# A change to a kernel

A Trainium2 kernel in raw Bass. Each change is traced through the code before it is run; then its result is given, and at the end why.

## The inputs

From the reference program:

~~~python
kernel_name = 'mk_flamingo_gated_d4_seqx_r4_f0add8'
~~~

The reference program's inputs, by name, type and shape:

~~~text
x: float32 [8, 256, 256]
ctx_768: float32 [8, 77, 192]
mask_BxS_bf1: bool [8, 256]
mask_BxS2_bf1: bool [8, 77]
g_xattn: float32 [4]
g_ffn: float32 [4]
L0_xattn_Wq: float32 [256, 128]
L0_xattn_Wk: float32 [192, 128]
L0_xattn_Wv: float32 [192, 256]
L0_xattn_W_film_in: float32 [256, 512]
L0_xattn_b_film_in: float32 [512]
L0_xattn_W_film_out: float32 [256, 512]
L0_xattn_b_film_out: float32 [512]
L0_xattn_g_norm_in: float32 [256]
L0_xattn_b_norm_in: float32 [256]
L0_xattn_g_norm_out: float32 [256]
L0_xattn_b_norm_out: float32 [256]
L0_xattn_g_ffn: float32 [256]
L0_xattn_b_ffn: float32 [256]
L0_xattn_W1: float32 [256, 1024]
L0_xattn_b1: float32 [1024]
L0_xattn_W2: float32 [1024, 256]
L0_xattn_b2: float32 [256]
L0_xattn_log_dt: float32 [256]
L0_xattn_A_re: float32 [256, 64]
L0_xattn_A_im: float32 [256, 64]
L0_xattn_C_re: float32 [256, 64]
L0_xattn_C_im: float32 [256, 64]
L0_xattn_D_skip: float32 [256]
L0_xattn_mod_gate: float32 []
L0_ffn_w_router: float32 [256, 8]
L0_ffn_w1: float32 [8, 256, 1024]
L0_ffn_b1: float32 [8, 1024]
L0_ffn_w2: float32 [8, 1024, 256]
L0_ffn_b2: float32 [8, 256]
L1_xattn_w_q: float32 [256, 1024]
L1_xattn_w_k: float32 [192, 1024]
L1_xattn_w_v: float32 [192, 1024]
L1_xattn_w_out: float32 [1024, 256]
L1_xattn_b_out: float32 [256]
L1_ffn_W1: float32 [8, 256, 1024]
L1_ffn_b1: float32 [8, 1024]
L1_ffn_W2: float32 [8, 1024, 256]
L1_ffn_b2: float32 [8, 256]
L1_ffn_Wr: float32 [256, 8]
L1_ffn_br: float32 [8]
L2_xattn_Wq: float32 [256, 1024]
L2_xattn_Wk: float32 [192, 1024]
L2_xattn_Wv: float32 [192, 1024]
L2_xattn_Wout: float32 [1024, 256]
L2_xattn_bout: float32 [256]
L2_ffn_router_w: float32 [8, 256]
L2_ffn_gate_w: float32 [8, 704, 256]
L2_ffn_up_w: float32 [8, 704, 256]
L2_ffn_down_w: float32 [8, 256, 704]
L3_xattn_Wq: float32 [256, 512]
L3_xattn_Wk: float32 [192, 512]
L3_xattn_Wv: float32 [192, 512]
L3_xattn_Wo: float32 [512, 256]
L3_xattn_bo: float32 [256]
L3_ffn_Wg: float32 [16, 256]
L3_ffn_We_gate: float32 [16, 128, 256]
L3_ffn_We_up: float32 [16, 128, 256]
L3_ffn_We_down: float32 [16, 256, 128]
L3_ffn_Ws_gate: float32 [512, 256]
L3_ffn_Ws_up: float32 [512, 256]
L3_ffn_Ws_down: float32 [256, 512]
L3_ffn_Wsg: float32 [1, 256]
~~~

## The kernel

This version passes the check below. Parts that the changes do not touch are left out, as marked.

~~~python
import math
from contextlib import ExitStack
import concourse.bass as bass
from concourse import mybir
F32 = mybir.dt.float32
F16 = mybir.dt.float16
U32 = mybir.dt.uint32
U8 = mybir.dt.uint8
ALU = mybir.AluOpType
ACT = mybir.ActivationFunctionType
X = mybir.AxisListType.X
P = 128
B, S, D = 8, 256, 256
NT = B * S // P
KD = D // P
G, DV = 77, 192
KC, CP = 2, DV // 2
GA = B * G
EPS = 1e-5
WSCALE = 64.0
INV = 1.0 / WSCALE
NEG = -1.0e30
SLOT = 4096
PIECE = 2048
# ... lines 25 to 32 left out
KROW = 384
R_GIN, R_BIN, R_GF, R_BF, R_GOUT, R_BOUT = range(6)
R_FI, R_FO, NR_ = 6, 8, 10
# ... lines 36 to 41 left out
NRC = 48 + 34
J_X0, J_F0, J_X1, J_X2, J_X3, J_SH, J_E3 = 0, 1, 2, 4, 6, 7, 8
def build(nc, a, out):
    ctx = ExitStack()
    with ctx:
        def sb(name, shape, dt=F32):
            return ctx.enter_context(nc.sbuf_tensor(name, shape, dt))
        def sem(name):
            return ctx.enter_context(nc.semaphore(name))
        x = sb("x_resid", [P, NT, D])
        xT = sb("xT", [P, 2, KD, B * S], F16)
        raw = sb("w_raw", [P, 2, PIECE])
# ... lines 54 to 56 left out
        less = sb("less", [P, 8, 8])
        tok1 = sb("token_numbers", [P, NT])
        wsp = sb("w_split", [P, 2, 2, SLOT], F16)
        ctxs = sb("ctx_split", [CP, 2, KC, GA], F16)
# ... lines 61 to 66 stand in the diff
        cst = sb("consts", [P, NCST])
        ident, iota = cst[:, 0:P], cst[:, C_IOTA:C_IOTA + 16]
        sc = sb("scalars", [P, 17])
        tg = sb("tanh_gates", [P, 8])
        wgt = sb("expert_weights", [P, NT, 17])
        st6 = sb("bn_stats", [P, NT, 6])
        mean = sb("mean", [P, NT])
        rstd = sb("rstd", [P, NT])
        sm = sb("small", [P, 8, NT])
        xn = sb("xn", [P, 4, D])
# ... lines 77 to 79 left out
        tmk = sb("text_mask", [P, NT])
# ... lines 81 to 84 left out
        ps = ctx.enter_context(nc.psum_tensor("ps", [P, 8, 512], F32))
        kdram = nc.dram_tensor("s4_kernel", [D, KROW, 2], F16, kind="Internal").ap()
        xnd = nc.dram_tensor("normed_rows", [B * S, D], F32, kind="Internal").ap()
        xacc = nc.dram_tensor("residual_rows", [B * S + TROWS, D], F32, kind="Internal").ap()
        wd = [nc.dram_tensor(f"split_experts_{l}", [8, P, (N1[l] + N2[l]) // 2], F32, kind="Internal").ap() for l in range(3)]
        class Area:
            def __init__(self, at=0):
                self.at = at
            def f32(self, *dims):
                n = math.prod(dims)
                v = arena[:, self.at:self.at + n]
                self.at += n
                assert self.at <= ARENA, self.at
                return shaped(v, dims)
            def f16(self, *dims):
                n = math.prod(dims)
                v = arena[:, self.at:self.at + n // 2].bitcast(F16)
                self.at += n // 2
                assert self.at <= ARENA, self.at
                return shaped(v, dims)
        def shaped(v, dims):
            if len(dims) == 1:
                return v
            names = "abcde"[:len(dims)]
            return v.rearrange(f"p ({' '.join(names)}) -> p {' '.join(names)}",
                               **{n: d for n, d in zip(names, dims)})
# ... lines 111 to 126 left out
        def credit(name, n):
            s = sem(name)
            credits.append((s, n))
            return s
# ... lines 131 to 139 left out
        def mm3(out_ap, lhs, rhs, start, stop):
            pe.matmul(out_ap, lhs(0), rhs(0), start=start, stop=False)
            pe.matmul(out_ap, lhs(0), rhs(1), start=False, stop=False)
            return pe.matmul(out_ap, lhs(1), rhs(0), start=False, stop=stop)
# ... lines 144 to 148 left out
        def settled(eng):
            eng.reg_add(carrier[id(eng)], carrier[id(eng)], 1)
        def start_carrier(eng):
            eng.reg_mov(carrier[id(eng)], 0)
        class Norm:
# ... lines 154 to 156 left out
            xn, full, hi = sem("norm_tile_ready"), sem("norm_tile_transposed"), sem("norm_hi_ready")
# ... lines 158 to 183 left out
            def act_stats(self):
                act.wait_ge(self.var, self.rs + 1)
                act.activation(sm[:, 3], sm[:, 2], ACT.Sqrt, bias=eps_t[:, 0:1]).then_inc(self.std, 1)
# ... lines 187 to 189 left out
            def dve_low(self, i):
                for k in range(4):
                    t = 4 * i + k
                    dve.wait_ge(self.hi, self.rt + t + 1)
                    dve.tensor_tensor(xT[:, 1, :, bass.ds(t * P, P)], ps[:, k, 0:D].rearrange("p (c n) -> p c n", c=KD),
                                      xT[:, 0, :, bass.ds(t * P, P)], ALU.subtract).then_inc(self.free, 1)
            def dve_kept(self, i):
                for k in range(4):
                    self.normalise(self.keep[:, 4 * i + k, :], 4 * i + k).then_inc(self.xn, 1)
            def dve_tiles(self):
# ... lines 200 to 207 left out
                with dve.Fori(0, NT // 4) as i:
# ... lines 209 to 213 left out
                    for k in range(4):
                        dve.tensor_tensor(xn[:, k], xn[:, k], b, ALU.add).then_inc(self.xn, 1)
                    self.dve_low(i)
            def pe_tile(self, t, k, src):
                pe.wait_ge(self.xn, self.rt + t + 1)
# ... lines 219 to 235 left out
            def act_tiles(self):
                with act.Fori(0, NT // 4) as i:
                    for k in range(4):
# ... lines 239 to 241 left out
                        act.activation(xT[:, 0, :, bass.ds(t * P, P)], ps[:, k, 0:D].rearrange("p (c n) -> p c n", c=KD),
                                       ACT.Copy).then_inc(self.hi, 1)
# ... lines 244 to 261 left out
        class Route:
# ... lines 263 to 303 left out
            def tiles(self):
                layer, den = self.layer, self.den
# ... lines 306 to 397 left out
            def pe_part(self):
                if self.layer < 3:
                    pe.wait_ge(self.sel, self.layer + 1)
                    pe.matmul(ps[:, 5, 0:NT * 8], tri[:], self.h[:, :, 0:8], start=True, stop=True)
                    for t in range(NT - 1):
                        rest = NT - 1 - t
                        src = self.h[:, t:t + 1, 0:8].to_broadcast([P, rest, 8])
# ... lines 405 to 423 left out
            def act_part(self):
# ... lines 425 to 427 left out
                if self.layer < 3:
                    for t in range(NT):
                        if t % 4 == 0:
                            act.wait_ge(self.s_oh, 4 * self.layer + t // 4 + 1)
                        m = act.activation(self.oh_tok[:, 2 * t:2 * t + 2, :], self.oh_hi[:, 2 * t:2 * t + 2, :], ACT.Copy,
                                           scale=tok1[:, t:t + 1])
                        if t % 4 == 3:
                            m.then_inc(self.s_tk, 1)
            def dve_part(self):
# ... lines 437 to 448 left out
                m1 = self.mx[:, :, 0:1].to_broadcast([P, NT, ne])
                m2 = self.mx[:, :, 1:2].to_broadcast([P, NT, ne])
# ... lines 451 to 475 left out
                den = self.den[:]
# ... lines 477 to 508 left out
        NCH = B * S // TOK
# ... lines 510 to 740 left out
            def walk(self, fori, eng):
                NH = self.NH
                def body(i, k, last):
                    nxt = (i, 1) if k == 0 else (i + 1, 0)
                    for j in range(NH):
                        nx = j + self.LAG
                        if nx < NH:
                            eng.up(i, k, nx)
                        elif not last:
                            eng.up(*nxt, nx - NH)
                        eng.down(i, k, j)
                        if j == self.turn_at and not last:
                            eng.turn(*nxt)
                eng.turn(0, 0)
                for j in range(self.LAG):
                    eng.up(0, 0, j)
                eng.slot_weights()
                with fori(0, NTILE // 2) as i:
                    body(i, 0, False)
                    body(i, 1, False)
                body(NTILE // 2, 0, True)
# ... lines 762 to 1031 left out
            def walk(self, fori, eng):
                on_act = isinstance(eng, AttnACT)
                bodies, tail = (self.bodies_act, self.tail_act) if on_act else (self.bodies, self.tail)
                for e in self.first:
                    eng.event(*e, 0)
                for body in bodies[:self.h]:
                    for e in body:
                        eng.event(*e, 0)
                with fori(0, B - 1 - self.h) as i:
                    for e in bodies[self.h]:
                        eng.event(*e, i)
                for e in bodies[B - 1] + tail:
                    eng.event(*e, 0)
# ... lines 1045 to 1132 left out
        class AttnPE:
# ... lines 1134 to 1181 left out
            def pv(self, g, bk, k):
                A = self.A
                if A.merged:
                    at = 0 if k == "pvhalf" else S
                    for kc in range(5):
                        rows = A.kc[kc]
# ... lines 1188 to 1198 left out
        class AttnACT:
            def __init__(self, A):
                self.A = A
            def event(self, k, b, g, i):
# ... lines 1203 to 1210 left out
                elif k == "scores":
                    for t in range(2):
                        act.wait_ge(A.s_ar, 2 * T + t + 1)
                        if A.merged:
                            act.activation(A.pr[:, r, t, :].rearrange("p (a n) -> p a n", a=2),
                                           ps[:, 2 * t:2 * t + 2, 0:GA // 2], ACT.Exp,
                                           scale=-1.0, bias=A.mx[:, r, t, 0:1],
                                           accum_out=A.sm[:, r, t, 0:1])
                            act.drain().then_inc(A.s_ex, 1)
                        else:
                            for h in range(4):
                                m = act.activation(A.pr[:, r, t, h, :], ps[:, 2 * r + t, h * G:(h + 1) * G], ACT.Exp,
                                                   scale=-1.0, bias=A.mx[:, r, t, h:h + 1])
                            m.then_inc(A.s_ex, 1)
                elif k == "norm":
# ... lines 1226 to 1232 left out
                    else:
                        act.activation(A.heads(r, 0), A.pr[:, r, :, :, :], ACT.Copy).then_inc(A.s_hi, 2)
        class AttnDVE:
            def __init__(self, A):
                self.A = A
            def event(self, k, b, g, i):
                A = self.A
                T, r = b * A.G + g + i * A.G, g % 2
                if k in ("kv", "k", "v", "q", "pv"):
                    key = (k, b, g)
                    dve.wait_ge(A.s_ph, A.high[key] + A.sh * i + 1)
                    for view, dst, scale in A.entry(k, b, g, i)[1] if k != "pv" else [A.odrain(g)]:
# ... lines 1245 to 1250 left out
                elif k == "low":
                    if A.merged:
                        for t in range(2):
                            dve.wait_ge(A.s_hi, 2 * T + t + 1)
                            dve.scalar_tensor_tensor(A.hl[:, r, t, 1, 0:GA], A.pr[:, r, t, :], A.sm[:, r, t, 1:2],
                                                     A.hl[:, r, t, 0, 0:GA], ALU.mult, ALU.subtract).then_inc(A.s_lo, 1)
                    else:
                        dve.wait_ge(A.s_hi, 2 * T + 2)
                        dve.tensor_tensor(A.heads(r, 1), A.pr[:, r, :, :, :], A.heads(r, 0), ALU.subtract).then_inc(A.s_lo, 2)
# ... lines 1260 to 1264 left out
            def maxima(self, T, g, r):
                A = self.A
                for t in range(2):
                    dve.wait_ge(A.s_sf, 2 * T + t + 1)
                    if A.merged:
                        src = ps[:, 2 * t:2 * t + 2, 0:GA // 2]
                        dve.tensor_reduce(A.mx[:, r, t, 0:1], src, mybir.AxisListType.XY, ALU.min).then_inc(A.s_ar, 1)
                    else:
                        src = ps[:, 2 * r + t, 0:4 * G].rearrange("p (h k) -> p h k", h=4)
                        dve.tensor_reduce(A.mx[:, r, t, :], src, X, ALU.min).then_inc(A.s_ar, 1)
            def norm(self, T, r):
                A = self.A
                dve.wait_ge(A.s_ex, 2 * T + 2 + A.cex)
                if A.merged:
                    dve.reciprocal(A.sm[:, r, :, 1:2], A.sm[:, r, :, 0:1]).then_inc(A.s_p, 1)
# ... lines 1280 to 1287 left out
        class AttnSP:
            def __init__(self, A, sp):
                self.A, self.sp = A, sp
            def run(self, between):
                A, sp = self.A, self.sp
                for T in range(B * A.G):
# ... lines 1294 to 1300 left out
                    for t in range(2):
                        sp.wait_ge(A.s_lo, 2 * T + t + 1)
# ... lines 1303 to 1346 left out
        class KGen:
# ... lines 1348 to 1365 left out
            def act_part(self):
                n = [0]
                def step(dst, src, fn, **kw):
                    n[0] += 1
                    act.wait_ge(self.s_d, n[0])
                    act.activation(dst, src, fn, **kw)
                    act.drain().then_inc(self.s_a, 1)
# ... lines 1373 to 1500 left out
        L0 = Area()
        xtext = L0.f32(NT, D)
        u = L0.f16(2, NT, D)
        ystart = L0.at
# ... lines 1505 to 1511 stand in the diff
        class Attn0:
            def __init__(self):
                ar = Area(ystart)
                self.q = ar.f16(2, S)
                self.k = ar.f16(2, H0 * G)
                self.v = ar.f16(2, D)
                self.s = ar.f32(2, H0, G)
# ... lines 1519 to 1625 stand in the diff
                                  bcast(iota, 8), ALU.add)
                dve.tensor_tensor(less[:], bcast(iota[:, 0:8], 8), iota[:, 0:8].unsqueeze(2).to_broadcast([P, 8, 8]), ALU.is_lt)
                dve.tensor_scalar(tok1[:], cst[:, C_TOK:C_TOK + NT], 1.0, None, ALU.add)
                dve.wait_ge(s_rows, N_ROWS)
                dve.tensor_copy(self.mb[:].rearrange("p a b -> p (a b)"), mk8[:])
                dve.tensor_copy(tmk[:], tm8[:])
                dve.memset(self.k[:].rearrange("p a b -> p (a b)"), 0.0)
# ... lines 1633 to 1725 stand in the diff
                        g = TR * i + par
                        act.wait_ge(self.s_tfree, g + 1)
                        src = bass.AP(tensor=kdram.tensor, offset=g * (TG * KROW * 2),
                                      ap=[[2, P], [KROW * 2, TG], [1, 2 * S]])
                        act.dma_start(tz[:, par].rearrange("p d l c -> p d (l c)"), src).then_inc(self.s_t[par], 16)
            def pe_part(self):
                with pe.Fori(0, D // TG // TR) as i:
                    for par in range(TR):
                        g = TR * i + par
                        pe.wait_ge(self.s_t[par], 16 * (i + 1))
                        pe.wait_ge(self.s_yfree, g + 1)
                        for k in range(TG):
                            d = g * TG + k
                            o = ps[:, par, k * NT:(k + 1) * NT]
                            def uu(h, a0=0, st=1):
                                return u[:, h, a0::st, bass.ds(d, 1)].rearrange("p t o -> p (t o)")
                            mm3(o, lambda h: tz[:, par, k, 0:P, h], lambda h: uu(h), True, True)
                            for a_, b_ in ((0, 0), (0, 1), (1, 0)):
                                m = pe.matmul(o[:, 1::2], tz[:, par, k, P:2 * P, a_], uu(b_, 0, 2), start=False,
# ... lines 1745 to 1781 stand in the diff
        def finish_stage():
            n = stage[0]
            prog["dve"].append(lambda: barrier(dve, 2, n))
# ... lines 1785 to 1801 left out
        def load_rows():
            act.dma_start(rows[:], a["rows"].partition_broadcast(P)).then_inc(s_rows, 16)
# ... lines 1804 to 1917 left out
        def job_pieces(job, parts):
            r = []
            for n, (src, rows_, at) in enumerate(parts):
                w = src.shape[1]
                r.append(Piece(src, rows_, w, job=job, at=at, first=n == 0, last=n == len(parts) - 1).number)
            return r
# ... lines 1924 to 1927 left out
        def expert_pieces(name, layer, cuts):
# ... lines 1929 to 1934 left out
                if layer == 2:
                    r.append(Piece(a[name + "r"][e], 64, D, dram=wd[2][e][:, 4096:4096 + D]).number)
            pieces[r[-1]].last_of_group = True
# ... lines 1938 to 1944 stand in the diff
        STREAM += expert_pieces("we0", 0, full_cuts) + [e0]
        HOOKS[e0] = job_pieces(J_X1, halves("wx1")) + job_pieces(J_X1 + 1, halves("wx1c"))
        gates[len(pieces)] = n1.stage + 1
# ... lines 1948 to 1963 left out
        def sp_piece(sp):
            def load(n):
# ... lines 1966 to 1968 left out
                sp.dma_start(raw[0:p.rows, n % 2, 0:p.n], p.src).then_inc(s_raw[n % 2], 16)
# ... lines 1970 to 1977 left out
        def pool_piece(pool):
            def split(n):
# ... lines 1980 to 1989 left out
                at = p.at if p.dram is None else 0
                to = stg[:, p.staged % 2] if p.dram is not None else wsp[0:p.rows, p.job % 2]
                height = p.rows if p.dram is None else P
                if height > p.rows:
# ... lines 1994 to 1999 stand in the diff
                pool.drain()
                for c0, c1 in blocks:
                    pool.tensor_copy(to[:, 0, at + c0:at + c1], raw[0:height, n % 2, c0:c1])
# ... lines 2003 to 2008 left out
                    pool.drain().then_inc(s_w, 1)
            return split
        tmpw = wsp[:].rearrange("p a h n -> p (a h n)").bitcast(F32)
# ... lines 2012 to 2017 stand in the diff
        def _(sp):
            sp.dma_start(cst[:], a["cst"]).then_inc(s_const, 16)
            sp.dma_start(xT[:].rearrange("p a b c -> p (a b c)")[:, 0:8 * D].bitcast(F32), a["s4"]).then_inc(s_const, 16)
            sp.dma_start(LDT, a["ldt"].partition_broadcast(P)).then_inc(s_const, 16)
            sp.dma_start(sc[:], a["sc"].partition_broadcast(P)).then_inc(s_const, 16)
            sp.dma_start(mk8[:], a["cmask"].partition_broadcast(P)).then_inc(s_const, 16)
            sp.dma_start(tm8[:], a["tmask"]).then_inc(s_const, 16)
            sp.wait_ge(s_zero, 1)
# ... lines 2026 to 2031 stand in the diff
                sp.dma_start(b2r[r:r + 1, 17 * D:20 * D], a["brow"].rearrange("(a n) -> a n", a=1)).then_inc(s_tmp, 16)
            sp.dma_start(x[:], a["x"]).then_inc(s_x, 16)
            def biases():
# ... lines 2035 to 2069 left out
        def _(pool):
# ... lines 2071 to 2073 left out
                pool.memset(spare[:, col:col + 1], 0.0).then_inc(s, n)
            pool.memset(ones[:], 1.0)
            pool.memset(eps_t[:], EPS)
            pool.memset(b2s.rearrange("p a b -> p (a b)"), 0.0)
# ... lines 2078 to 2084 stand in the diff
                i.then_inc(s_pst, 1)
                pool.wait_ge(s_pst, n_step[0])
            ch = [ctxs[:, h].rearrange("p k n -> p (k n)") for h in range(2)]
            step(pool.tensor_copy(ch[0], ctxr))
# ... lines 2089 to 2093 left out
            for r in (0, 32):
                step(pool.tensor_scalar(b2r[r:r + 1], b2r[r:r + 1], WSCALE, 1.0, ALU.mult, ALU.mult))
                step(pool.tensor_copy(b2f[r:r + 1], b2r[r:r + 1]))
            step(pool.tensor_tensor(b2f[32:33], b2r[32:33], b2f[32:33], ALU.subtract))
# ... lines 2098 to 2103 stand in the diff
                    for n in BESIDE[step_]:
                        split(n)
                elif isinstance(step_, Sorted):
                    SortedPool(step_, pool).run(lambda t: t - 3 in HOOKS[step_] and split(HOOKS[step_][t - 3]))
# ... lines 2108 to 2110 left out
        def _(_pe):
# ... lines 2112 to 2115 left out
        def _(_act):
# ... lines 2117 to 2120 left out
        def _(_dve):
# ... lines 2122 to 2129 left out
    def kp(w, rows=P):
# ... lines 2131 to 2187 left out
~~~

## The check

Each version is built for the chip and then run in the instruction-level simulator with its race detector on. The run must end, and the outputs must be finite and agree with the reference within bounds. A version can fail by a data race, a semaphore race, a deadlock, NaN or inf, wrong values, a read of memory that it has not written, or a refusal by the build. The simulator fills memory that was never written with NaN and refuses most reads of bytes that still belong to an earlier tile.

## Change 1, to the kernel above

~~~diff
--- before.py
+++ after.py
@@ -61,6 +61,7 @@
         rws = sb("router_split", [P, 2, NRC], F16)
         b1c = sb("b1_cols", [P, 136])
         b2m = sb("b2_mlp_out", [33, 4, D], F16)
+        frow = sb("film_rows", [33, 4 * D], F16)
         ones = sb("ones16", [P, P], F16)
         tri = sb("tri16", [P, P], F16)
         rev = sb("rev16", [P, P], F16)
@@ -1505,7 +1506,9 @@
         y = L0.f32(NT, D)
         rows = L0.f32(NROW)
         TG, TR = 4, 4
+        tz0 = L0.at
         tz = L0.f16(TR, TG, S, 2)
+        f0s = L0.f32(NT, D)
         H0, DH0, KTOP = 4, 32, 32
         def row(n, w=D):
             return rows[:, n * D:n * D + w]
@@ -1519,107 +1522,128 @@
                 self.w = ar.f32(2, H0, G)
                 self.m1 = ar.f32(2, H0, 8)
                 self.m2 = ar.f32(2, H0, 8)
+                self.nm = ar.f32(2, H0)
                 self.den = ar.f32(2, H0)
                 self.am = ar.f32(2, G)
                 self.amT = ar.f16(2, S)
-                self.f = xn[:, 0:2, :].rearrange("p a b -> p (a b)")
-                self.xl = xn[:, 2, :]
-                self.uh = ar.f16(2, 2, D)
                 self.mb = ar.f32(B, G)
                 assert ar.at <= ystart + NT * D
+                ar = Area(tz0)
+                self.e = ar.f32(2, H0, G)
+                self.uh = ar.f16(2, 2, D)
+                assert ar.at <= tz0 + TR * TG * S
                 self.s_z = sem("a0_zero_ready")
                 self.s_f = sem("a0_pe_done")
                 self.s_hi = sem("a0_hi_done")
                 self.s_lo = sem("a0_dve_done")
-                self.s_arg = sem("a0_exp_arg")
+                self.s_arg = sem("a0_maximum_ready")
                 self.s_ex = sem("a0_exp_done")
                 self.s_ff = sem("a0_film_full")
                 self.s_fr = credit("a0_film_free", 2)
                 self.s_u = sem("a0_u_ready")
                 self.s_r = sem("a0_u_reversed")
-                self.s_uc = credit("a0_u_copied", 2)
+                self.s_uc = credit("a0_u_copied", 1)
             def w0(self, at, n, rows_=P):
                 return lambda h: wsp[0:rows_, J_X0 % 2, h, at:at + n]
+            def walk(self, fori, step):
+                step(-1, False, False, True)
+                step(0, False, True, True)
+                with fori(0, B - 2) as i:
+                    step(i + 1, True, True, True)
+                step(B - 1, True, True, False)
+                step(B, True, False, False)
             def pe_part(self):
                 pe.wait_ge(s_w, J_X0 + 1)
                 pe.wait_ge(self.s_z, 1)
-                self.walk(pe.Fori, self.pe_batch, self.pe_film)
-            def walk(self, fori, batch, film):
-                batch(0, None)
-                with fori(0, B - 1) as i:
-                    batch(i + 1, lambda t: film(i, t))
-                for t in range(2):
-                    film(B - 1, t)
-            def pe_batch(self, i, film):
-                def cx(k):
-                    return lambda h: ctxs[:, h, k, bass.ds(i * G, G)]
-                pe.wait_ge(self.s_fr, 2 * i + 2 if film is None else 2 * i)
-                pe.wait_ge(self.s_uc, 2 * i + 2 if film is None else 2 * i)
-                for k in range(KC):
-                    mm3(ps[:, 0, 0:G], self.w0(2304 + k * P, P, CP), cx(k), k == 0, k == KC - 1)
-                for k in range(KC):
-                    mm3(ps[0:G, 1, 0:D], cx(k), self.w0(2304 + 256 + k * D, D, CP), k == 0, k == KC - 1)
-                for k in range(KD):
-                    m = mm3(ps[:, 2, 0:S], self.w0(k * P, P), lambda h: xT[:, h, k, bass.ds(i * S, S)],
-                            k == 0, k == KD - 1)
+                self.walk(pe.Fori, self.pe_step)
+            def pe_step(self, i, prev, rounds, nxt):
+                q = i + 1
+                def cx(j, k):
+                    return lambda h: ctxs[:, h, k, bass.ds(j * G, G)]
+                if rounds or prev:
+                    pe.wait_ge(self.s_lo, 3 * q)
+                if prev:
+                    for t in range(2):
+                        m = pe.transpose(ps[0:G, 4, t * P:(t + 1) * P], self.am[:, t, :], ident)
+                    for k in range(KC):
+                        m = mm3(ps[0:G, 4, S:S + D], cx(i - 1, k), self.w0(2304 + 256 + k * D, D, CP), k == 0, k == KC - 1)
+                if nxt:
+                    for k in range(KC):
+                        mm3(ps[:, 0, 0:G], self.w0(2304 + k * P, P, CP), cx(i + 1, k), k == 0, k == KC - 1)
+                    for k in range(KD):
+                        m = mm3(ps[:, 0, P:P + S], self.w0(k * P, P), lambda h: xT[:, h, k, bass.ds((i + 1) * S, S)],
+                                k == 0, k == KD - 1)
                 m.then_inc(self.s_f, 1)
-                pe.wait_ge(self.s_lo, 4 * i + 1)
-                for t in range(2):
-                    m = mm3(ps[:, 3 + t, 0:H0 * G], lambda h: self.q[:, h, t * P:(t + 1) * P],
-                            lambda h: self.k[:, h, :], True, True)
-                m.then_inc(self.s_f, 1)
-                if film:
+                pe.wait_ge(self.s_lo, 3 * q + 1)
+                if prev:
+                    for c in range(KD):
+                        m = mm3(ps[:, 5, c * S:(c + 1) * S], lambda h: self.v[0:G, h, c * P:(c + 1) * P],
+                                lambda h: self.amT[0:G, h, :], True, True)
+                    m.then_inc(self.s_f, 1 if nxt else 2)
+                if nxt:
                     for t in range(2):
-                        film(t)
-                pe.wait_ge(self.s_lo, 4 * i + 2)
-                for t in range(2):
-                    m = pe.transpose(ps[0:G, 5, t * P:(t + 1) * P], self.am[:, t, :], ident)
-                m.then_inc(self.s_f, 1)
-                pe.wait_ge(self.s_lo, 4 * i + 3)
-                for c in range(KD):
-                    m = mm3(ps[:, 6, c * S:(c + 1) * S], lambda h: self.v[0:G, h, c * P:(c + 1) * P],
-                            lambda h: self.amT[0:G, h, :], True, True)
-                m.then_inc(self.s_f, 1)
-            def pe_film(self, i, t):
-                pe.wait_ge(self.s_lo, 4 * i + 4)
-                pe.wait_ge(self.s_fr, 2 * i + t + 1)
-                for k in range(KD):
-                    m = mm3(ps[:, 7 if t == 0 else 0, :], lambda h: xT[:, h, k, bass.ds(i * S + t * P, P)],
-                            self.w0(256 + k * 2 * D, 2 * D), k == 0, k == KD - 1)
-                m.then_inc(self.s_ff, 1)
-                pe.wait_ge(self.s_u, 2 * i + t + 1)
-                pe.wait_ge(self.s_uc, 2 * i + t + 1)
-                pe.matmul(ps[:, 1 + t, :], rev[:], self.uh[:, t].rearrange("p h d -> p (h d)"),
-                          start=True, stop=True).then_inc(self.s_r, 1)
+                        m = mm3(ps[:, 2 + t, 0:H0 * G], lambda h: self.q[:, h, t * P:(t + 1) * P],
+                                lambda h: self.k[:, h, :], True, True)
+                    m.then_inc(self.s_f, 1 if prev else 2)
+                if prev:
+                    pe.wait_ge(self.s_lo, 3 * q + 2)
+                    for t in range(2):
+                        n = 2 * (i - 1) + t
+                        pe.wait_ge(self.s_fr, 2 * n + 2)
+                        for bank, at in ((6, 256), (1, 1280)):
+                            pe.matmul(ps[:, bank, :], ones[0:33, :], frow[0:33, 2 * D * (bank == 1):2 * D * (bank == 1) + 2 * D],
+                                      start=True, stop=False)
+                            for k in range(KD):
+                                m = mm3(ps[:, bank, :], lambda h: xT[:, h, k, bass.ds((i - 1) * S + t * P, P)],
+                                        self.w0(at + k * 2 * D, 2 * D), False, k == KD - 1)
+                        m.then_inc(self.s_ff, 1)
+                    for t in range(2):
+                        n = 2 * (i - 1) + t
+                        pe.wait_ge(self.s_u, n + 1)
+                        pe.wait_ge(self.s_uc, n + 1)
+                        pe.matmul(ps[:, 7, :], rev[:], self.uh[:, t].rearrange("p h d -> p (h d)"),
+                                  start=True, stop=True).then_inc(self.s_r, 1)
             def kblocks(self, h):
                 return [(self.k[DH0 * b:DH0 * (b + 1), h, b * G:(b + 1) * G], ps[DH0 * b:DH0 * (b + 1), 0, 0:G])
                         for b in range(H0)]
             def act_part(self):
                 act.wait_ge(self.s_z, 1)
-                self.walk(act.Fori, self.act_batch, self.act_film)
-            def act_batch(self, i, film):
-                act.wait_ge(self.s_f, 4 * i + 1)
-                for o, v in self.kblocks(0):
-                    act.activation(o, v, ACT.Copy, scale=INV)
-                act.activation(self.v[0:G, 0, :], ps[0:G, 1, 0:D], ACT.Copy, scale=INV)
-                act.activation(self.q[:, 0, :], ps[:, 2, 0:S], ACT.Copy, scale=INV).then_inc(self.s_hi, 1)
-                if film:
+                self.walk(act.Fori, self.act_step)
+            def act_step(self, i, prev, rounds, nxt):
+                q = i + 1
+                act.wait_ge(self.s_f, 3 * q + 1)
+                if prev:
+                    act.activation(self.amT[0:G, 0, :], ps[0:G, 4, 0:S], ACT.Copy)
+                    m = act.activation(self.v[0:G, 0, :], ps[0:G, 4, S:S + D], ACT.Copy, scale=INV)
+                if nxt:
+                    for o, v in self.kblocks(0):
+                        act.activation(o, v, ACT.Copy, scale=INV)
+                    m = act.activation(self.q[:, 0, :], ps[:, 0, P:P + S], ACT.Copy, scale=INV)
+                m.then_inc(self.s_hi, 1 if prev else 2)
+                if rounds:
+                    act.wait_ge(self.s_arg, i + 1)
                     for t in range(2):
-                        film(t)
-                act.wait_ge(self.s_arg, i + 1)
-                act.activation(self.s[:], self.s[:], ACT.Exp, scale=DH0 ** -0.5)
-                act.activation(self.w[:], self.w[:], ACT.Exp, scale=DH0 ** -0.5).then_inc(self.s_ex, 1)
-                act.wait_ge(self.s_f, 4 * i + 3)
-                act.activation(self.amT[0:G, 0, :], ps[0:G, 5, 0:S], ACT.Copy).then_inc(self.s_hi, 1)
-                act.wait_ge(self.s_f, 4 * i + 4)
+                        for h in range(H0):
+                            m = act.activation(self.e[:, t, h, :], self.s[:, t, h, :], ACT.Exp,
+                                               scale=DH0 ** -0.5, bias=self.nm[:, t, h:h + 1])
+                    m.then_inc(self.s_ex, 1)
+                if not prev:
+                    return
+                act.wait_ge(self.s_f, 3 * q + 2)
                 settled(act)
-                act.activation(xT[:, 0, :, bass.ds(i * S, S)], shaped(ps[:, 6, :], (KD, S)), ACT.Copy)\
+                act.activation(xT[:, 0, :, bass.ds((i - 1) * S, S)], shaped(ps[:, 5, :], (KD, S)), ACT.Copy)\
                     .then_inc(self.s_hi, 1)
-            def act_film(self, i, t):
-                act.wait_ge(self.s_r, 2 * i + t + 1)
-                settled(act)
-                act.activation(u[:, :, 2 * i + t, :], shaped(ps[:, 1 + t, :], (2, D)), ACT.Copy)\
-                    .then_inc(self.s_uc, 1)
+                for t in range(2):
+                    n = 2 * (i - 1) + t
+                    act.wait_ge(self.s_ff, n + 1)
+                    settled(act)
+                    act.activation(f0s[:, n, :], ps[:, 1, 0:D], ACT.Copy, scale=INV).then_inc(self.s_fr, 1)
+                for t in range(2):
+                    n = 2 * (i - 1) + t
+                    act.wait_ge(self.s_r, n + 1)
+                    settled(act)
+                    act.activation(u[:, :, n, :], shaped(ps[:, 7, :], (2, D)), ACT.Copy)\
+                        .then_inc(self.s_uc, 1)
             def dve_part(self):
                 dve.tensor_tensor(iota16[:].rearrange("p (a b) -> p a b", b=16),
                                   cst[:, C_K16:C_K16 + 8].unsqueeze(2).to_broadcast([P, 8, 16]),
@@ -1633,93 +1657,92 @@
                 dve.drain()
                 dve.tensor_scalar(self.mb[:], self.mb[:], -NEG, NEG, ALU.mult, ALU.add)
                 dve.tensor_scalar(tmk[:], tmk[:], 1.0 / H0, None, ALU.mult)
-                dve.tensor_scalar(row(R_FI, 4 * D), row(R_FI, 4 * D), sc[:, 8:9], None, ALU.mult)
-                dve.drain()
-                dve.tensor_scalar(row(R_FI), row(R_FI), 1.0, None, ALU.add)
-                dve.tensor_scalar(row(R_FO), row(R_FO), 1.0, None, ALU.add)
-                dve.tensor_scalar(sm[:, 4, 1:2], sc[:, 8:9], INV, None, ALU.mult)
                 dve.drain().then_inc(self.s_z, 1)
-                self.walk(dve.Fori, self.dve_batch, self.dve_film)
-            def dve_batch(self, i, film):
-                dve.wait_ge(self.s_hi, 3 * i + 1)
-                for (o, v), (oh, _) in zip(self.kblocks(1), self.kblocks(0)):
-                    dve.scalar_tensor_tensor(o, v, INV, oh, ALU.mult, ALU.subtract)
-                dve.scalar_tensor_tensor(self.v[0:G, 1, :], ps[0:G, 1, 0:D], INV, self.v[0:G, 0, :], ALU.mult, ALU.subtract)
-                dve.scalar_tensor_tensor(self.q[:, 1, :], ps[:, 2, 0:S], INV, self.q[:, 0, :], ALU.mult, ALU.subtract)\
+                self.walk(dve.Fori, self.dve_step)
+            def dve_step(self, i, prev, rounds, nxt):
+                q = i + 1
+                if rounds:
+                    dve.wait_ge(self.s_f, 3 * q)
+                    for t in range(2):
+                        dve.tensor_tensor(self.s[:, t], shaped(ps[:, 2 + t, 0:H0 * G], (H0, G)),
+                                          self.mb[:, bass.ds(i, 1), :].to_broadcast([P, H0, G]), ALU.add)
+                    dve.drain()
+                    self.round(0)
+                dve.wait_ge(self.s_hi, 2 * q + 1)
+                if prev:
+                    dve.tensor_tensor(self.amT[0:G, 1, :], ps[0:G, 4, 0:S], self.amT[0:G, 0, :], ALU.subtract)
+                    m = dve.scalar_tensor_tensor(self.v[0:G, 1, :], ps[0:G, 4, S:S + D], INV, self.v[0:G, 0, :],
+                                                 ALU.mult, ALU.subtract)
+                if nxt:
+                    for (o, v), (oh, _) in zip(self.kblocks(1), self.kblocks(0)):
+                        dve.scalar_tensor_tensor(o, v, INV, oh, ALU.mult, ALU.subtract)
+                    m = dve.scalar_tensor_tensor(self.q[:, 1, :], ps[:, 0, P:P + S], INV, self.q[:, 0, :],
+                                                 ALU.mult, ALU.subtract)
+                m.then_inc(self.s_lo, 1 if prev else 2 if rounds else 3)
+                if rounds:
+                    self.round(1)
+                if prev:
+                    dve.wait_ge(self.s_hi, 2 * q + 2)
+                    dve.tensor_tensor(xT[:, 1, :, bass.ds((i - 1) * S, S)], shaped(ps[:, 5, :], (KD, S)),
+                                      xT[:, 0, :, bass.ds((i - 1) * S, S)], ALU.subtract).then_inc(self.s_lo, 1)
+                if rounds:
+                    self.round(2)
+                if prev:
+                    self.film(i - 1, 0)
+                if rounds:
+                    self.round(3)
+                if prev:
+                    self.film(i - 1, 1)
+                if not rounds:
+                    return
+                dve.wait_ge(self.s_ex, i + 1)
+                dve.scalar_tensor_tensor(self.e[:], self.w[:], NEG, self.e[:], ALU.is_equal, ALU.mult)
+                dve.drain()
+                dve.tensor_reduce(self.den[:], self.e[:], X, ALU.add)
+                dve.drain()
+                dve.reciprocal(self.den[:], self.den[:])
+                dve.drain()
+                dve.tensor_tensor(self.den[:], self.den[:],
+                                  tmk[:, bass.ds(2 * i, 2)].unsqueeze(2).to_broadcast([P, 2, H0]), ALU.mult)
+                dve.drain()
+                dve.tensor_tensor(self.e[:], self.e[:], self.den[:].unsqueeze(3).to_broadcast([P, 2, H0, G]), ALU.mult)
+                dve.drain()
+                dve.tensor_reduce(self.am[:], self.e[:].rearrange("p t h g -> p t g h"), X, ALU.add)\
                     .then_inc(self.s_lo, 1)
-                dve.drain()
-                dve.wait_ge(self.s_f, 4 * i + 2)
+            def round(self, r):
+                src = self.s if r == 0 else self.w
+                mx = self.m1 if r == 0 else self.m2
                 for t in range(2):
-                    dve.tensor_tensor(self.s[:, t], shaped(ps[:, 3 + t, 0:H0 * G], (H0, G)),
-                                      self.mb[:, bass.ds(i, 1), :].to_broadcast([P, H0, G]), ALU.add)
-                dve.drain()
-                for r in range(KTOP // 8):
-                    src = self.s if r == 0 else self.w
-                    mx = self.m1 if r == 0 else self.m2
-                    for t in range(2):
-                        for h in range(H0):
-                            dve.max(mx[:, t, h, :], src[:, t, h, :])
-                    dve.drain()
-                    for t in range(2):
-                        for h in range(H0):
-                            dve.match_replace(self.w[:, t, h, :], mx[:, t, h, :], src[:, t, h, :], NEG)
-                    dve.drain()
-                    if film and r < 2:
-                        film(r)
-                mx = self.m1[:, :, :, 0:1].to_broadcast([P, 2, H0, G])
-                dve.tensor_tensor(self.s[:], self.s[:], mx, ALU.subtract)
-                dve.tensor_tensor(self.w[:], self.w[:], mx, ALU.subtract)
-                dve.drain().then_inc(self.s_arg, 1)
-                dve.wait_ge(self.s_ex, i + 1)
-                dve.tensor_tensor(self.s[:], self.s[:], self.w[:], ALU.subtract)
-                dve.drain()
-                dve.tensor_reduce(self.den[:], self.s[:], X, ALU.add)
-                dve.drain()
-                dve.reciprocal(self.den[:], self.den[:])
-                dve.drain()
+                    for h in range(H0):
+                        dve.max(mx[:, t, h, :], src[:, t, h, :])
+                dve.drain()
+                if r == 0:
+                    dve.tensor_scalar(self.nm[:], self.m1[:, :, :, 0], -DH0 ** -0.5, None, ALU.mult).then_inc(self.s_arg, 1)
                 for t in range(2):
-                    dve.tensor_scalar(self.den[:, t, :], self.den[:, t, :], tmk[:, bass.ds(2 * i + t, 1)], None, ALU.mult)
-                dve.drain()
-                dve.tensor_tensor(self.s[:], self.s[:], self.den[:].unsqueeze(3).to_broadcast([P, 2, H0, G]), ALU.mult)
-                dve.drain()
-                dve.tensor_reduce(self.am[:], self.s[:].rearrange("p t h g -> p t g h"), X, ALU.add)
-                dve.drain().then_inc(self.s_lo, 1)
-                dve.wait_ge(self.s_hi, 3 * i + 2)
-                dve.tensor_tensor(self.amT[0:G, 1, :], ps[0:G, 5, 0:S], self.amT[0:G, 0, :], ALU.subtract)\
-                    .then_inc(self.s_lo, 1)
-                dve.wait_ge(self.s_hi, 3 * i + 3)
-                dve.tensor_tensor(xT[:, 1, :, bass.ds(i * S, S)], shaped(ps[:, 6, :], (KD, S)),
-                                  xT[:, 0, :, bass.ds(i * S, S)], ALU.subtract).then_inc(self.s_lo, 1)
-            def dve_film(self, i, t):
-                tt_ = 2 * i + t
-                dve.drain()
-                dve.wait_ge(self.s_ff, tt_ + 1)
-                dve.tensor_scalar(self.xl, xtext[:, tt_, :], mean[:, bass.ds(tt_, 1)], rstd[:, bass.ds(tt_, 1)],
+                    for h in range(H0):
+                        dve.match_replace(self.w[:, t, h, :], mx[:, t, h, :], src[:, t, h, :], NEG)
+                dve.drain()
+            def film(self, j, t):
+                n = 2 * j + t
+                xl, xm = xn[:, 2 * t], xn[:, 2 * t + 1]
+                dve.tensor_scalar(xl, xtext[:, n, :], mean[:, bass.ds(n, 1)], rstd[:, bass.ds(n, 1)],
                                   ALU.subtract, ALU.mult)
-                dve.scalar_tensor_tensor(self.f, ps[:, 7 if t == 0 else 0, :], sm[:, 4, 1:2], row(R_FI, 2 * D),
-                                         ALU.mult, ALU.add).then_inc(self.s_fr, 1)
-                dve.drain()
-                dve.tensor_tensor(self.xl, self.xl, row(R_GIN), ALU.mult)
-                dve.drain()
-                dve.tensor_tensor(self.xl, self.xl, row(R_BIN), ALU.add)
-                dve.drain()
-                dve.tensor_tensor(self.xl, self.xl, self.f[:, 0:D], ALU.mult)
-                dve.drain()
-                dve.tensor_tensor(self.xl, self.xl, self.f[:, D:2 * D], ALU.add)
-                dve.drain()
-                dve.tensor_copy(self.uh[:, t, 0, :], self.xl)
-                dve.drain()
-                dve.tensor_tensor(self.uh[:, t, 1, :], self.xl, self.uh[:, t, 0, :], ALU.subtract)\
-                    .then_inc(self.s_u, 1)
+                dve.drain()
+                dve.wait_ge(self.s_ff, n + 1)
+                dve.scalar_tensor_tensor(xm, ps[:, 6, 0:D], INV, xl, ALU.mult, ALU.mult)
+                dve.scalar_tensor_tensor(xtext[:, n, :], ps[:, 1, D:2 * D], INV, xtext[:, n, :], ALU.mult, ALU.add)
+                dve.drain()
+                dve.scalar_tensor_tensor(xl, ps[:, 6, D:2 * D], INV, xm, ALU.mult, ALU.add).then_inc(self.s_fr, 1)
+                dve.drain()
+                dve.tensor_copy(self.uh[:, t, 0, :], xl)
+                dve.drain()
+                dve.tensor_tensor(self.uh[:, t, 1, :], xl, self.uh[:, t, 0, :], ALU.subtract).then_inc(self.s_u, 1)
         class Conv:
             def __init__(self):
                 self.s_t = [sem(f"toeplitz_loaded_{r}") for r in range(TR)]
                 self.s_tfree = credit("toeplitz_used", TR)
                 self.s_y = sem("conv_full")
                 self.s_yfree = credit("conv_bank_free", TR)
-                self.s_ff = sem("film_out_full")
-                self.s_ffree = credit("film_out_free", 2)
-                self.f = xn[:].rearrange("p a b -> p (a b)")[:, 0:2 * D]
             def act_part(self):
                 with act.Fori(0, D // TG // TR) as i:
                     for par in range(TR):
@@ -1745,37 +1768,16 @@
                                               stop=True, skip_group_check=True)
                         m.then_inc(self.s_y, 1)
                         pe.drain().then_inc(self.s_tfree, 1)
-                with pe.Fori(0, NT // 2) as i:
-                    for par in range(2):
-                        t = 2 * i + par
-                        pe.wait_ge(self.s_ffree, t + 1)
-                        for k in range(KD):
-                            m = mm3(ps[:, 4 + par, :], lambda h: xT[:, h, k, bass.ds(t * P, P)],
-                                    lambda h: wsp[:, J_X0 % 2, h, 1280 + k * 2 * D:1280 + (k + 1) * 2 * D], k == 0, k == KD - 1)
-                        m.then_inc(self.s_ff, 1)
                 pe.drain().then_inc(s_wfree, 1)
             def dve_part(self):
                 with dve.Fori(0, D // TG // TR) as i:
                     for par in range(TR):
                         g = TR * i + par
                         dve.wait_ge(self.s_y, g + 1)
-                        dve.tensor_copy(y[:, :, bass.ds(g * TG, TG)].rearrange("p t d -> p d t"),
-                                        shaped(ps[:, par, 0:TG * NT], (TG, NT))).then_inc(self.s_yfree, 1)
-                dve.drain()
-                f = self.f
-                with dve.Fori(0, NT // 2) as i:
-                    for par in range(2):
-                        t = 2 * i + par
-                        dve.wait_ge(self.s_ff, t + 1)
-                        dve.scalar_tensor_tensor(f, ps[:, 4 + par, :], sm[:, 4, 1:2], row(R_FO, 2 * D), ALU.mult, ALU.add)\
-                            .then_inc(self.s_ffree, 1)
+                        yg, fg, xg = (v[:, :, bass.ds(g * TG, TG)].rearrange("p t d -> p d t") for v in (y, f0s, xtext))
+                        dve.tensor_tensor(yg, shaped(ps[:, par, 0:TG * NT], (TG, NT)), fg, ALU.mult).then_inc(self.s_yfree, 1)
                         dve.drain()
-                        dve.tensor_tensor(y[:, t, :], y[:, t, :], f[:, 0:D], ALU.mult)
-                        dve.drain()
-                        dve.tensor_tensor(y[:, t, :], y[:, t, :], f[:, D:2 * D], ALU.add)
-                        dve.drain()
-                        dve.tensor_tensor(y[:, t, :], y[:, t, :], xtext[:, t, :], ALU.add)
-                        dve.drain()
+                        dve.tensor_tensor(yg, yg, xg, ALU.add)
         s_rows = sem("rows_loaded")
         N_CONST, N_ROWS = 16 * 8, 16
         stage = [0]
@@ -1938,7 +1940,7 @@
             return r
         HOOKS = {}
         full_cuts = [(0, 2048), (2048, 4096)]
-        STREAM = job_pieces(J_X0, [(a["wx0"][:, 0:1152], P, 0), (a["wx0"][:, 1152:2304], P, 1152), (a["wx0c"], CP, 2304)])
+        STREAM = job_pieces(J_X0, [(a["wx0"][:, 0:1280], P, 0), (a["wx0"][:, 1280:2304], P, 1280), (a["wx0c"], CP, 2304)])
         STREAM += job_pieces(J_F0, halves("wf0"))
         gates = {STREAM[-2]: 2, len(pieces): 5}
         pieces_before_experts = len(pieces)
@@ -1994,6 +1996,18 @@
                     pool.memset(raw[p.rows:P, n % 2, 0:p.n], 0.0)
                     pool.drain()
                 blocks = [(c, min(c + 1024, p.n)) for c in range(0, p.n, 1024)]
+                if n == STREAM[0]:
+                    for k in range(KD):
+                        w0, w1 = (raw[:, n % 2, 256 + 512 * k + D * j:512 + 512 * k + D * j] for j in range(2))
+                        pool.tensor_tensor(xn[:, 2 + k], w0, xn[:, 1], ALU.mult)
+                        pool.drain()
+                        pool.tensor_tensor(w1, w1, xn[:, 2 + k], ALU.add)
+                        pool.tensor_tensor(w0, w0, xn[:, 0], ALU.mult)
+                    pool.drain()
+                if n in STREAM[0:2]:
+                    v = raw[:, n % 2, p.n - 1024:p.n]
+                    pool.tensor_scalar(v, v, sc[:, 8:9], 1.0, ALU.mult, ALU.mult)
+                    pool.drain()
                 for c0, c1 in blocks:
                     v = raw[0:height, n % 2, c0:c1]
                     pool.tensor_scalar(v, v, WSCALE, 1.0, ALU.mult, ALU.mult)
@@ -2012,6 +2026,7 @@
         b2r = tmpw[0:33, 0:20 * D]
         ctxr = tmpw[0:CP, 20 * D:20 * D + KC * GA]
         rwr = tmpw[:, 20 * D + KC * GA:20 * D + KC * GA + NRC]
+        frr = tmpw[0:33, 20 * D + KC * GA + NRC:26 * D + KC * GA + NRC]
         s_tmp = sem("temporaries_loaded")
         s_zero = sem("skip_cleared")
         @block.sync
@@ -2026,6 +2041,9 @@
             sp.dma_start(dsk[0:P:16, :], a["dskip"]).then_inc(s_const, 16)
             sp.dma_start(b1c[:], a["b1"]).then_inc(s_const, 16)
             sp.dma_start(ctxr, a["ctx"]).then_inc(s_tmp, 16)
+            sp.dma_start(xn[:, 0:2].rearrange("p a b -> p (a b)"), a["rows"][0:2 * D].partition_broadcast(P)).then_inc(s_tmp, 16)
+            sp.dma_start(frr[:, 0:2 * D], a["rows"][0:2 * D].partition_broadcast(33)).then_inc(s_tmp, 16)
+            sp.dma_start(frr[:, 2 * D:6 * D], a["rows"][R_FI * D:(R_FI + 4) * D].partition_broadcast(33)).then_inc(s_tmp, 16)
             sp.dma_start(rwr, a["wr"]).then_inc(s_tmp, 16)
             for r in (0, 32):
                 sp.dma_start(b2r[r:r + 1, 0:17 * D], a["b2"]).then_inc(s_tmp, 16)
@@ -2078,7 +2096,7 @@
             pool.wait_ge(s_const, N_CONST)
             pool.tensor_copy(tri[:], cst[:, C_TRI:C_TRI + P])
             pool.tensor_copy(rev[:], cst[:, C_REV:C_REV + P])
-            pool.wait_ge(s_tmp, 96)
+            pool.wait_ge(s_tmp, 144)
             n_step = [0]
             def step(i):
                 n_step[0] += 1
@@ -2098,6 +2116,18 @@
             pool.tensor_copy(b2m[:, 0, :], b2s[:, 0, :])
             pool.tensor_copy(b2m[:, 1:4, :], b2s[:, 17:20, :])
             pool.drain().then_inc(s_cdone, 1)
+            gin, bin_, fi, fo = frr[:, 0:D], frr[:, D:2 * D], frr[:, 2 * D:4 * D], frr[:, 4 * D:6 * D]
+            step(pool.tensor_scalar(frr[:, 2 * D:6 * D], frr[:, 2 * D:6 * D], sc[0:33, 8:9], 1.0, ALU.mult, ALU.mult))
+            step(pool.tensor_scalar(fi[:, 0:D], fi[:, 0:D], 1.0, 1.0, ALU.mult, ALU.add))
+            pool.tensor_scalar(fo[:, 0:D], fo[:, 0:D], 1.0, 1.0, ALU.mult, ALU.add)
+            step(pool.tensor_tensor(bin_, bin_, fi[:, 0:D], ALU.mult))
+            pool.tensor_tensor(fi[:, D:2 * D], fi[:, D:2 * D], bin_, ALU.add)
+            step(pool.tensor_tensor(fi[:, 0:D], fi[:, 0:D], gin, ALU.mult))
+            pool.memset(frow[:], 0.0)
+            step(pool.tensor_scalar(frr[:, 2 * D:6 * D], frr[:, 2 * D:6 * D], WSCALE, 1.0, ALU.mult, ALU.mult))
+            for r in (0, 32):
+                step(pool.tensor_copy(frow[r:r + 1], frr[r:r + 1, 2 * D:6 * D]))
+            step(pool.tensor_tensor(frow[32:33], frr[32:33, 2 * D:6 * D], frow[32:33], ALU.subtract))
             split = pool_piece(pool)
             for step_ in STREAM:
                 if isinstance(step_, Attn):
~~~

### Trace

1. The hunks in order.
- New `frow` [33, 1024] f16.
- `tz0` marks the start of `tz`; `f0s` f32(16, 256) is added behind it.
- Attn0 gains `nm`. `uh` moves onto the `tz` bytes, `e` is added there, and `s_uc` credit goes from 2 to 1.
- The walk becomes skewed steps -1..B. Banks: 0 K and Q, 2/3 scores, 4 amT and V, 5 merge, 6 film in, 1 film out, 7 reversal.
- The row preparation leaves DVE. The exp takes a bias, and masking uses `is_equal`.
- The Conv film loop is removed; `f0s` and `xtext` feed the drain of Conv.
- The `wx0` cut moves to 1280. Pool folds gain and gate into the raw weights.
- `frr` temporaries, three more DMAs (`s_tmp` 96 to 144), and Pool building `frow`.

2. Space. Attn0 at `ystart`: 256+308+256+616+616+64+64+8+8+154+256+616 = 3222 words, under 4096. On `tz`: 616+512 = 1128, under 4096. `frr` ends at 20·256+1232+82+1536 = 7970 of 8192 words. `f0s` adds 16 KiB to the arena; `ARENA` and several buffers are not printed, so no total can be formed.

3. Do the `s_f` counts close? Step -1: 1, then `1 if prev else 2` = 2, total 3. Step 0: 1+2. Middle: 1+1+1. Step 7: 1, then 2 from the merge (`1 if nxt else 2`). Step 8: 1+2. Each step ends at 3(q+1), which is what the next DVE `wait_ge(self.s_f, 3 * q)` wants. The count holds.

4. `s_lo`: step -1 gives 3; step 0 gives 2, then 1 from `am`; middle steps give 1 (low parts), 1 (xT low), 1 (`am`). Step 8 gives 2, and PE there asks at most 3·9+2 = 29; the value reached is 27+2. `s_hi`: 2 at once without prev, 1+1 with it; DVE waits 2q+1 and 2q+2. Both are met.

5. Deadlock in a middle step? DVE round 0 needs only the previous step's scores, then raises `s_arg`. ACT first raises `s_hi`, then waits `s_arg`, then does the exps and xT. PE needs `s_lo` 3q+1, then 3q+2, then film. Film n=0 waits `s_fr` >= 2 (the credit); n=1 waits 4, so both ACT's and DVE's increments for n=0. DVE's `film(j,0)` needs only `s_ff`. Reversal n waits `s_uc` n+1: 1 from the credit, 2 after ACT's copy. No cycle forms. ACT cannot run a film ahead to fill `s_fr` for DVE, since its next film needs `s_ff`, which needs the full count.

6. PSUM reuse. Bank 0: K's group stops before Q's `start=True`, which clears bits and not data, so K at 0:77 survives. Bank 4 is the same for amT and V. Their last readers are the DVE low parts, before `s_lo` 3q of the next step. Bank 2/3 are read by DVE before a drain and before the increment that PE awaits. Bank 5's last reader is xT low, counted in the next 3q. Banks 6 and 1 are held by `s_fr`, bank 7 by `s_uc`.

7. Is bank 1 read by two engines at once? ACT reads `ps[:, 1, 0:D]` after `s_ff` n+1; DVE reads `ps[:, 1, D:2 * D]` after the same wait, second after its bank 6 read. Nothing orders them. The Trainium skill's PSUM page lists read against read on one bank and quadrant as a collision on silicon. The bytes are disjoint and neither access writes, so no value dependency is violated; whether the check's detector counts such a pair is not settled by the printed lines. This stays open as the main risk.

8. SBUF reuse. `uh[:, t]` is rewritten in step q after `s_hi` 2q+1, which follows `s_f` 3q+1, and PE issues that after the previous reversals. `am` is rewritten after the same wait, past its transposes. `e` is overwritten by ACT only after `s_arg` of the next step, which DVE raises after reducing `e` and drains. `s` and `nm` are rewritten after `s_ex`. `k` and `q` are rewritten after `s_f` 3q+1, so after the previous scores.

9. `tz` loads over `e` and `uh`: ACT issues them after its own last u copy, which waited `s_r` 16, so PE had read `uh`; `e`'s last reader raised `s_lo` to 27, which PE awaited in step 8 before ACT's `s_f`. Ordered. `f0s`, written by ACT, is read by Conv's DVE; `u`, from ACT to Conv's PE, had the same need, and the lines joining the stages are left out.

10. Conv no longer ends with a drain after the `xg` add; the next reader of `y` comes after `barrier(dve, 2, n)` or other left-out lines. Not decided here.

11. Masking: replaced entries are exactly NEG. A masked context entry also becomes -1e30 in `s`, but its exp is 0, so `is_equal` keeps a zero. The bias `-DH0 ** -0.5` times m1 matches exp(scale·(s-m)) for rows with a valid entry. A row with none had zero denominator in the old form too, where s and w would both give exp 1. `tmk` carries 1/H0 and is applied through `2 * i, 2`.

12. Film algebra. Wanted: (xhat·gin+bin)·F+shift. Pool: `w1 += w0*bin`, then `w0 *= gin`, then gate on the last 1024 columns: 256:1280 for piece 0 and 0:1024 for piece 1. Bias: fi0 = 1+g·b0, fi1 += bin·fi0, fi0 *= gin, all ×64. `frow` rows 0 and 32 hold hi and lo, the rest zero from the memset, against `ones[0:33]`. Output: `f0s` is the gain and `xtext` plus shift is the residual, and `xl` reads `xtext` before it is updated, with a drain between. Values agree.

13. `s_tmp`: three more DMAs give 144. Pool steps wait on `s_pst`, and the unstepped instructions precede a stepped one before their readers. `frow` is finished before Pool splits J_X0, and PE waits `s_w`. All these operands are SBUF, legal for Pool; each DVE instruction has at most one PSUM input.

14. Does anyone else use `xn` before Pool folds piece 0? SP loads `xn[:, 0:2]` early and Pool writes `xn[:, 2:4]`. Film's use comes after `s_w`. `dve_tiles` also writes `xn`, and `dve_kept` writes `self.keep` instead; which of them the first Norm uses is left out. Its row operands would precede the `s_rows` wait in Attn0, which speaks mildly against `dve_tiles`.

15. Weighing: counts, bank reuse and algebra close. The riskiest new access is the reuse of `uh`, closed by `dve.wait_ge(self.s_hi, 2 * q + 1)`. Open are the joint read of bank 1, early use of `xn`, and arena space. A pass is the likelier forecast, a data race the next.

Verdict before the run: it passes the check (chance of passing: 69 in 100).

### Result

The version failed with a data race.

~~~text
PsumBankConflict: PSUM bank conflict (core 0): Activation READ(ps) and the earlier DVE READ(ps) both use PSUM bank 1, partitions 0-31, and nothing orders them: the earlier instruction is DVE instruction #313 and engine Activation is only synchronized with DVE instructions through #294.
Prior Instruction I-17649 : DVE TensorScalarPtr out=[dt.float32@arena_set:R[DVE_tmp_17636][[23400, 128], [1, 256]]] in=[dt.float32@ps_set+768:[[4096, 128], [1, 256]], 0.015625, dt.float32@arena_set:R[DVE_tmp_17636][[23400, 128], [1, 256]]] op0=AluOpType.mult reverse0=False op1=AluOpType.add reverse1=False apply_transpose=False is_tensor_scalar_addr=False is_scalar_tensor_tensor=True is_tensor_tensor_scan=False negate_second_output=False 
Current Instruction I-13995 : ACT Activation out=[dt.float32@arena_set:R[Activation_tmp_13993][[23400, 128], [1, 256]]] in=[dt.float32@ps_set+512:[[4096, 128], [1, 256]], 0, 0.015625, 0] func=ActivationFunctionType.Copy  update:S[a0_film_free]++1
~~~

## Trying a fix

Step 7 found it: DVE #313 reads `ps_set+768`, bank 1's second half, while Activation reads `ps_set+512`, its first. Activation knows DVE only through #294. The repair must order the pair; ACT's existing `s_fr` increment can do it, before `film` reads bank 1.

~~~diff
--- before.py
+++ after.py
@@ -1730,4 +1730,5 @@
                 dve.drain()
                 dve.wait_ge(self.s_ff, n + 1)
+                dve.wait_ge(self.s_fr, 2 * n + 3)
                 dve.scalar_tensor_tensor(xm, ps[:, 6, 0:D], INV, xl, ALU.mult, ALU.mult)
                 dve.scalar_tensor_tensor(xtext[:, n, :], ps[:, 1, D:2 * D], INV, xtext[:, n, :], ALU.mult, ALU.add)
~~~

Before film n, `s_fr` holds 2 of credit plus 2n; ACT's copy makes it 2n+3, and DVE's own increment comes later. ACT reaches that copy without needing DVE's film n, so no cycle forms. Its next bank 1 read follows PE's wait for 2n+4, which counts DVE's increment. No space is added. Early use of `xn` and the left-out lines around the end of Conv could still hide a second fault, but a pass is likelier. Chance of passing: 76 in 100.

The patched version passed the check.

The pass confirms that ordering ACT's bank 1 read before DVE's removes the reported conflict; the patched version was not run on a chip. The patch cures the fault and keeps the change. Placed ahead of the `xm` line, the wait also holds DVE's bank 6 read behind ACT's copy, which the fault does not require, since ACT does not read bank 6. By the printed lines, the wait could stand directly before the `xtext` update instead (not run).

## Why change 1 failed

The deciding rule is in the message and in the Trainium skill's PSUM page: two engines on one bank and quadrant must be ordered, even for reads of disjoint columns.

Before the change, each film bank had one reader per fill: DVE for the film products, ACT for the reversals. Where both engines read one fill, as with V in bank 1, DVE's wait on `s_hi` put its read behind ACT's.

A chip can be harmed. By that page, colliding reads raise `PSUM_COLLISION` and mostly return wrong data. Whether the two reads meet in time here depends on the schedule (not run).

The trace in hindsight. Step 7 named the right pair, then left it open because "The bytes are disjoint and neither access writes". That treated bank access as a matter of byte overlap. The page cited in that step says that disjoint columns and read against read both collide, and that the readers mostly get wrong data. So the printed lines and that page gave strong grounds to forecast a data race, although the check's text does not name bank conflicts.

Step 15 then weighed this below a pass and named the reuse of `uh` as the riskiest access, although step 7 had called bank 1 the main risk.

The counts in steps 3 and 4 and the sums in step 2 recount correctly. Step 6's "Banks 6 and 1 are held by `s_fr`" is right for PE refilling the banks. In the failing version `s_fr` did not order the two readers of one fill; in the patched version DVE's wait on it does.

To carry over. When a change makes ACT and DVE both drain one PSUM bank after the same PE semaphore, look for a wait that orders the two readers against each other. Disjoint columns and read-only access do not excuse its absence in a shared quadrant.
